# A change to a kernel

A Trainium2 kernel in raw Bass. Each change is traced through the code before it is run; then its result is given, and at the end why.

## The inputs

From the reference program:

~~~python
kernel_name = 'mk_decoder_preln_d4_seqx_r8_5da453'
~~~

The reference program's inputs, by name, type and shape:

~~~text
x: float32 [32, 128, 128]
ctx_1024: float32 [32, 128, 128]
mask_BxS2_ik0: int32 [32, 128]
mask_BxSxS2_fk0: float32 [32, 128, 128]
L0_attn_in_proj_w: float32 [800, 128]
L0_attn_conv_w: float32 [512, 4]
L0_attn_conv_b: float32 [512]
L0_attn_dt_bias: float32 [32]
L0_attn_A_log: float32 [32]
L0_attn_D_skip: float32 [32]
L0_attn_norm_w: float32 [256]
L0_attn_out_proj_w: float32 [128, 256]
L0_attn_ln_w: float32 [128]
L0_attn_ln_b: float32 [128]
L0_xattn_Wq1: float32 [128, 512]
L0_xattn_Wk1: float32 [128, 512]
L0_xattn_Wv1: float32 [128, 512]
L0_xattn_Wk2: float32 [128, 512]
L0_xattn_Wv2: float32 [128, 512]
L0_xattn_Wo: float32 [512, 128]
L0_xattn_bo: float32 [128]
L0_ffn_gate_w: float32 [16, 128]
L0_ffn_gate_bias: float32 [16]
L0_ffn_Wg: float32 [16, 64, 128]
L0_ffn_Wu: float32 [16, 64, 128]
L0_ffn_Wd: float32 [16, 128, 64]
L0_ffn_Ws_g: float32 [128, 128]
L0_ffn_Ws_u: float32 [128, 128]
L0_ffn_Ws_d: float32 [128, 128]
L1_attn_Wc_down: float32 [128, 64]
L1_attn_Wq_up: float32 [64, 128]
L1_attn_Wkv_up: float32 [64, 16]
L1_attn_Wc_proj: float32 [128, 128]
L1_xattn_Wq: float32 [128, 128]
L1_xattn_bq: float32 [128]
L1_xattn_Wk: float32 [128, 128]
L1_xattn_bk: float32 [128]
L1_xattn_Wv: float32 [128, 128]
L1_xattn_bv: float32 [128]
L1_xattn_Wo: float32 [128, 128]
L1_xattn_bo: float32 [128]
L1_ffn_rw1: float32 [128, 128]
L1_ffn_rb1: float32 [128]
L1_ffn_rw2: float32 [128, 8]
L1_ffn_rb2: float32 [8]
L1_ffn_ew1: float32 [8, 128, 256]
L1_ffn_eb1: float32 [8, 256]
L1_ffn_ew2: float32 [8, 256, 128]
L1_ffn_eb2: float32 [8, 128]
L2_attn_wq: float32 [128, 128]
L2_attn_bq: float32 [128]
L2_attn_wk: float32 [128, 128]
L2_attn_bk: float32 [128]
L2_attn_wv: float32 [128, 128]
L2_attn_bv: float32 [128]
L2_xattn_wq: float32 [128, 128]
L2_xattn_wk: float32 [128, 128]
L2_xattn_wv: float32 [128, 128]
L2_xattn_fc_w: float32 [128, 128]
L2_xattn_fc_b: float32 [128]
L2_xattn_rel_table: float32 [511, 16]
L2_ffn_Wr: float32 [128, 8]
L2_ffn_Wu: float32 [7, 128, 512]
L2_ffn_Wg: float32 [7, 128, 512]
L2_ffn_Wd: float32 [7, 512, 128]
L2_ffn_Wu_s: float32 [128, 512]
L2_ffn_Wg_s: float32 [128, 512]
L2_ffn_Wd_s: float32 [512, 128]
L3_attn_key_param: float32 [1, 32, 128]
L3_attn_Wq: float32 [128, 128]
L3_attn_bq: float32 [128]
L3_attn_Wk: float32 [128, 128]
L3_attn_bk: float32 [128]
L3_attn_Wv: float32 [128, 128]
L3_attn_bv: float32 [128]
L3_attn_Wo: float32 [128, 128]
L3_attn_bo: float32 [128]
L3_xattn_Wout: float32 [128, 128]
L3_xattn_bout: float32 [128]
L3_ffn_weight_q: int8 [128, 128]
L3_ffn_weight_scale: float32 [128]
L3_ffn_bias: float32 [128]
~~~

## The kernel

This version passes the check below. Parts that the changes do not touch are left out, as marked.

~~~python
import concourse.bass as bass
import concourse.mybir as mybir
import numpy as np
from contextlib import ExitStack
F32 = mybir.dt.float32
BF16 = mybir.dt.bfloat16
ALU = mybir.AluOpType
ACT = mybir.ActivationFunctionType
AX = mybir.AxisListType
NB = 32
T = 128
D = 128
GROUP = 4
NG = NB // GROUP
BANK = 512
# ... lines 16 to 26 left out
    def sbuf(self, name, shape, dtype=F32):
        return self.ctx.enter_context(self.nc.sbuf_tensor(f"{self.name}_{name}", shape, dtype, side=self.side))
# ... lines 29 to 48 left out
        per, order.n = order.n, 0
# ... lines 50 to 54 left out
def pipelined(eng, order, start, body, per=None):
    start()
    before = order.n if order is not None else 0
# ... lines 58 to 60 left out
        per = base - before if per is None else per
# ... lines 62 to 70 left out
def bcast(ap, shape, axis):
    return ap.unsqueeze(axis).broadcast_to(shape)
def layernorm_stats(nc, dve, order, x, i, stats, moments, pad, count=GROUP):
    for u in range(count):
        last = nc.vector.bn_stats(stats[:, u, :], x[:, i * count + u, :])
# ... lines 76 to 78 left out
        last = nc.vector.bn_aggr(moments[:, u, :], stats[:, u, :])
# ... lines 80 to 86 left out
        last = nc.vector.tensor_scalar(h[:, u, :], x[:, i * count + u, :], moments[:, u, 0:1], rstd[:, u:u + 1],
                                       ALU.subtract, ALU.mult)
    return last
HEADS = 16
HD = D // HEADS
HALF = HEADS // 2
UNITS = 2 * GROUP
QUAD = 32
OWN = 4 * (4 * QUAD + HD)
def attention16_biased(nc, name, x, const, w, at, ctx_t):
    scale = float(HD) ** -0.5
    UNITS16 = 2 * NB
    with ExitStack() as ctx:
        L = Layer(nc, ctx, name, at.side)
# ... lines 101 to 106 left out
        q_t = L.sbuf("q_t", [D, 2, GROUP * T])
# ... lines 108 to 111 left out
        spread = L.sbuf("spread", [D, 4, 4, T])
        bias = L.sbuf("bias", [T, HEADS, T])
# ... lines 114 to 134 left out
        scored = L.sem("scored")
# ... lines 136 to 138 left out
        turned = L.sem("turned")
# ... lines 140 to 148 left out
        TURN_H, QUERIES, KEYS, VALUES, PROJECT = 1, 2, 3, 4, 6
        with nc.Block() as block:
# ... lines 151 to 159 left out
            def _(pe):
# ... lines 161 to 167 left out
                        last = nc.tensor.transpose(p_misc[:, u * T:(u + 1) * T], h[:, u, :], const["ident"][:, :])
# ... lines 169 to 172 left out
                def keys(j):
# ... lines 174 to 188 left out
                def scores(g):
# ... lines 190 to 194 left out
                    for k in range(2):
                        strip = slice(QUAD * (2 * half + k), QUAD * (2 * half + k + 1))
                        last = nc.tensor.matmul(p_score[g % 2][:, k, :, :], q_t[strip, j % 2, u * T:(u + 1) * T],
                                                spread[strip, s % 4, :, :], start=True, stop=True)
                    last.then_inc(scored, 1)
                def transposes(g):
                    pe.wait_ge(expd, g + 1)
                    for bank in range(2):
                        if g >= 1:
                            pe.wait_ge(turned_out, 2 * g + bank - 1)
                        for k in range(4):
                            last = nc.tensor.transpose(p_trans[:, bank, k, :], probs[:, g % 4, 4 * bank + k, :],
                                                       const["ident"][:, :])
                        last.then_inc(turned, 1)
# ... lines 209 to 266 left out
            def _(act):
                act.wait_ge(at.loaded, at.count)
                def copy_h(j):
                    act.wait_ge(trans, j + 1)
                    nc.scalar.copy(h_t[:, :], p_misc[:, :]).then_inc(h_t_ready, 1)
                def copy_queries(j):
                    act.wait_ge(proj, j * 3 + 1)
                    nc.scalar.activation(q_t[:, j % 2, :], p_misc[:, :], ACT.Copy, scale=scale).then_inc(q_ready, 1)
                def copy_keys(j):
                    act.wait_ge(proj, j * 3 + 2)
                    nc.scalar.copy(k_t[:, j % 2, :], p_misc[:, :]).then_inc(k_ready, 1)
                def exponent(g):
                    act.wait_ge(topped, g + 1)
                    for k in range(HALF):
                        last = nc.scalar.activation(probs[:, g % 4, k, :], probs[:, g % 4, k, :], ACT.Exp,
                                                    bias=minus_top[:, g % 4, k:k + 1])
                    last.then_inc(expd, 1)
                def copy_turned(g):
                    if g >= 4:
                        act.wait_ge(weighed, g // 2 - 1)
                    for bank in range(2):
                        act.wait_ge(turned, 2 * g + bank + 1)
# ... lines 289 to 307 left out
            def _(dve):
# ... lines 309 to 323 left out
                def add_bias(g):
                    half = g % 2
                    dve.wait_ge(scored, g + 1)
                    if g >= 4:
                        dve.wait_ge(turned, 2 * (g - 3))
# ... lines 329 to 383 left out
            def _(pool):
                def norm_scale(j):
                    layernorm_rstd(nc, pool, stats_ready, j, const["minus_half"], moments, rstd).then_inc(rstd_ready, 1)
                def spread_keys(s):
                    j, u = divmod(s, GROUP)
                    pool.wait_ge(k_ready, j + 1)
                    if s >= 4:
                        pool.wait_ge(scored, 2 * s - 6)
# ... lines 392 to 401 left out
def attention16_turned(nc, name, x, const, w, at, ctx_t=None, latent=False, causal=False, key_mask=False,
                       qkv_bias=False, out_bias=False):
    scale = float(HD) ** -0.5
    with ExitStack() as ctx:
        L = Layer(nc, ctx, name, at.side)
# ... lines 407 to 413 left out
        q_t = L.sbuf("q_t", [D, 2, GROUP * T])
# ... lines 415 to 428 left out
        scaled_bq = L.sbuf("scaled_bq", [D, 1])
# ... lines 430 to 456 left out
        scored = L.sem("scored")
# ... lines 458 to 476 left out
        TURN_H, LATENT, QUERIES, KEYS, VALUES, PROJECT = 1, 2, 3, 4, 5, 7
        with nc.Block() as block:
# ... lines 479 to 488 left out
            def _(pe):
# ... lines 490 to 497 left out
                        last = nc.tensor.transpose(p_misc[:, u * T:(u + 1) * T], h[:, u, :], const["ident"][:, :])
# ... lines 499 to 505 left out
                def keys(j):
# ... lines 507 to 526 left out
                def scores(b):
# ... lines 528 to 533 left out
                    for i in range(4):
                        out, row = score_buffer(b, i // 2)[:, i % 2, :, :], slice(QUAD * i, QUAD * i + 1)
# ... lines 536 to 540 left out
                    for i in range(4):
                        nc.tensor.matmul(score_buffer(b, i // 2)[:, i % 2, :, :], q_t[strip_of(i), q, tokens(b)],
                                         spread_k[strip_of(i), b % 2, :, :], start=not masks, stop=True).then_inc(scored, 1)
                def turn_top(b):
                    pe.wait_ge(reduced, 2 * b + 2)
                    nc.tensor.transpose(score_buffer(b, 1)[:, 0, 0, :], top[:, b % 2, :, :].rearrange("p h d -> p (h d)"),
                                        const["ident"][:, :]).then_inc(top_turned, 1)
                def turned_scores(b):
                    q = b // GROUP % 2
                    pe.wait_ge(spread_q_ready, b + 1)
                    pe.wait_ge(spread_top_ready, b + 1)
                    if b >= 1:
                        pe.wait_ge(expd, 2 * b)
                    if b + 1 < NB:
                        pe.wait_ge(reduced, 2 * b + 3)
                    if causal:
                        for i in range(4):
                            nc.tensor.matmul(turned_buffer(b, i // 2)[:, i % 2, :, :], causal_b[:, :],
                                             bcast(ident_b[:, :], [T, 4, T], 1), start=True, stop=False)
                    for i in range(4):
                        nc.tensor.matmul(turned_buffer(b, i // 2)[:, i % 2, :, :], k_t[strip_of(i), q, tokens(b)],
                                         spread_q[strip_of(i), b % 2, :, :], start=not causal, stop=False)
                    for i in range(4):
                        nc.tensor.matmul(turned_buffer(b, i // 2)[:, i % 2, :, :], minus[strip_of(i), :],
                                         spread_top[strip_of(i), b % 2, :, :], start=False, stop=True).then_inc(shifted, 1)
# ... lines 566 to 616 left out
            def _(act):
                act.wait_ge(at.loaded, at.count)
                act.wait_ge(setup, 1)
                def copy_prepared(j, step):
                    if j >= NG:
                        return
                    if step == TURN_H:
                        act.wait_ge(trans, j + 1)
                        nc.scalar.copy(h_t[:, :], p_misc[:, :]).then_inc(h_t_ready, 1)
                    if step == LATENT and latent:
                        act.wait_ge(lat_done, j + 1)
                        nc.scalar.copy(lat_t[:, :], p_misc[0:64, :]).then_inc(lat_ready, 1)
                    if step == QUERIES:
# ... lines 630 to 633 left out
                        else:
                            nc.scalar.activation(q_t[:, j % 2, :], p_misc[:, :], ACT.Copy, scale=scale).then_inc(q_ready, 1)
                    if step == KEYS:
                        act.wait_ge(proj, j * 3 + 2)
                        if qkv_bias:
                            nc.scalar.activation(k_t[:, j % 2, :], p_misc[:, :], ACT.Identity, bias=w["bk"][:, 0:1]).then_inc(k_ready, 1)
                        else:
                            nc.scalar.copy(k_t[:, j % 2, :], p_misc[:, :]).then_inc(k_ready, 1)
                def exponentials(b):
                    if b >= 2:
                        act.wait_ge(weighed, b - 1)
                    for half in range(2):
                        act.wait_ge(shifted, 4 * b + 2 * half + 2)
                        bias = {"bias": mask_col[:, b:b + 1]} if key_mask else {}
# ... lines 648 to 661 left out
            def _(dve):
# ... lines 663 to 689 left out
                def reduce(b):
                    for half in range(2):
                        dve.wait_ge(scored, 4 * b + 2 * half + 2)
# ... lines 693 to 719 left out
                    nc.vector.tensor_copy(ident_b[:, :], const["ident"][:, :])
# ... lines 721 to 758 left out
            def _(pool):
                def norm_scale(j):
                    layernorm_rstd(nc, pool, stats_ready, j, const["minus_half"], moments, rstd).then_inc(rstd_ready, 1)
                def spread(b):
                    q = b // GROUP % 2
                    pool.wait_ge(k_ready, b // GROUP + 1)
                    if b >= 2:
                        pool.wait_ge(scored, 4 * b - 4)
# ... lines 767 to 788 left out
def attention8(nc, name, x, const, w, at, ctx_t):
    HEADS8, HD8, KEYS, BLOCKS = 8, 64, 2 * T, 4
    PER = 3 * BLOCKS
    with ExitStack() as ctx:
        L = Layer(nc, ctx, name, at.side)
# ... lines 794 to 800 left out
        q_t = L.sbuf("q_t", [T, 2, BLOCKS, GROUP * T])
        keys = L.sbuf("keys", [T, 2, BLOCKS, GROUP, KEYS])
# ... lines 803 to 819 left out
        scored = L.sem("scored")
# ... lines 821 to 859 left out
        with nc.Block() as block:
# ... lines 861 to 869 left out
            def _(pe):
# ... lines 871 to 880 left out
                        last = nc.tensor.transpose(out[:, u * T:(u + 1) * T], h[:, u, :], const["ident"][:, :])
# ... lines 882 to 896 left out
                def scores(g):
# ... lines 898 to 902 left out
                    for b in (2 * half, 2 * half + 1):
                        for odd in range(2):
                            rows = slice(HD8 * odd, HD8 * (odd + 1))
# ... lines 906 to 908 left out
                    last.then_inc(scored, 1)
                def transposes(g):
                    pe.wait_ge(scaled, g + 1)
                    for pair in range(2):
                        out = ring("probs", g, pair)
                        for k in range(4):
                            last = nc.tensor.transpose(out[:, k * T:(k + 1) * T],
                                                       probs[:, g % 2, 2 * pair + k // 2, (k % 2) * T:(k % 2 + 1) * T],
                                                       const["ident"][:, :])
                        last.then_inc(filled, 1)
# ... lines 919 to 974 left out
            def _(act):
# ... lines 976 to 980 left out
                def copy_h(j):
                    nc.scalar.copy(h_t[:, j % 2, :], ring("h", j)[:, :]).then_inc(evicted, 1)
# ... lines 983 to 1010 left out
                def copy_output(s):
                    if s >= 1:
                        act.wait_ge(added, s)
                    nc.scalar.copy(update[:, :], ring("out", s)[:, 0:D]).then_inc(evicted, 1)
# ... lines 1015 to 1044 left out
            def _(dve):
# ... lines 1046 to 1053 left out
                def find_top(g):
                    dve.wait_ge(scored, g + 1)
# ... lines 1056 to 1058 left out
                    nc.vector.tensor_reduce(minus_top[:, g % 2, :], s, AX.X, ALU.max, negate=True).then_inc(topped, 1)
# ... lines 1060 to 1114 left out
def experts(nc, name, x, const, w, at, kind):
    gated = kind == "groups"
    n_exp = 16 if gated else 8
    per = 1 if gated else 2
# ... lines 1119 to 1121 left out
    PAIRS, ROWS = NG // 2, 2 * GROUP
# ... lines 1123 to 1126 left out
    with ExitStack() as ctx:
        L = Layer(nc, ctx, name, at.side)
# ... lines 1129 to 1159 left out
        p_out = L.psum("p_out", [T, BANK])
# ... lines 1161 to 1176 left out
        spread = L.sem("spread")
# ... lines 1178 to 1195 left out
        with nc.Block() as block:
# ... lines 1197 to 1200 left out
            def _(pe):
# ... lines 1202 to 1208 left out
                        last = nc.tensor.transpose(p_misc[:, u * T:(u + 1) * T], h[:, g % 2, u, :], const["ident"][:, :])
# ... lines 1210 to 1216 left out
                def route_logits(j):
# ... lines 1218 to 1220 left out
                    for n in range(2):
                        source = h_t[:, (2 * j + n) % 4, :] if gated else r1[:, n, :]
                        for u in range(GROUP):
                            row = n * GROUP + u
# ... lines 1225 to 1227 left out
                def turn_weights(g):
# ... lines 1229 to 1233 left out
                    for u in range(GROUP):
                        row = g % 2 * GROUP + u
# ... lines 1236 to 1244 left out
                def gate_step(k):
# ... lines 1246 to 1256 left out
                    if e < n_weights and s % per == 0:
# ... lines 1258 to 1263 left out
                        nc.tensor.matmul(p_spread[n % 2][:, :], pick[:, e, :], parts[:, g % 4, :], start=True, stop=True)\
                            .then_inc(spread, 1)
# ... lines 1266 to 1320 left out
            def _(act):
                act.wait_ge(at.loaded, at.count)
                def copy_h(g):
                    act.wait_ge(trans, g + 1)
                    nc.scalar.copy(h_t[:, g % 4, :], p_misc[:, :]).then_inc(h_t_ready, 1)
                def route_first(g):
                    act.wait_ge(r1_done, g + 1)
                    nc.scalar.activation(r1[:, g % 2, :], p_misc[:, :], ACT.Silu, bias=w["rb1"][:, 0:1]).then_inc(r1_ready, 1)
# ... lines 1329 to 1336 left out
                def copy_parts(g):
# ... lines 1338 to 1340 left out
                    nc.scalar.copy(parts[:, g % 4, :], p_misc[:, :]).then_inc(parts_ready, 1)
                def copy_out(g):
# ... lines 1343 to 1345 left out
                    nc.scalar.copy(out_t[:, :], p_out[:, :]).then_inc(out_t_ready, 1)
# ... lines 1347 to 1354 left out
                for k in range(NS):
# ... lines 1356 to 1359 left out
                    bias = {} if gated else {"bias": w["eb1"][:, k % steps:k % steps + 1]}
                    nc.scalar.activation(act_out[:, k % 4, :], p_gate[k % 2][:, :], ACT.Silu, **bias).then_inc(acted, 1)
# ... lines 1362 to 1380 left out
            def _(dve):
# ... lines 1382 to 1500 left out
                for k in range(NS):
# ... lines 1502 to 1516 left out
                    if e < n_weights:
                        n = g * n_weights + e
                        dve.wait_ge(spread, n + 1)
# ... lines 1520 to 1551 left out
def experts_routed(nc, name, x, const, w, at):
# ... lines 1553 to 1555 left out
    TILES = (NB * T + ROUTED * (T - 1)) // T
    ROWS = TILES * T + NB * T
    NONE = TILES * T
    HB = NB // 2
# ... lines 1560 to 1562 left out
    with ExitStack() as ctx:
        L = Layer(nc, ctx, name, at.side)
# ... lines 1565 to 1582 left out
        earlier = L.sbuf("earlier", [T, NB, NE])
# ... lines 1584 to 1645 left out
        with nc.Block() as block:
# ... lines 1647 to 1666 left out
            def _(pe):
# ... lines 1668 to 1674 left out
                        last = nc.tensor.transpose(p_turn[j % 2][:, u * T:(u + 1) * T], h[:, j * GROUP + u, :], const["ident"][:, :])
# ... lines 1676 to 1712 left out
                        last = nc.tensor.transpose(p_turn[1][:, u * T:(u + 1) * T], out_t[:, u * T:(u + 1) * T], const["ident"][:, :])
# ... lines 1714 to 1732 left out
                def turn_tile(t):
# ... lines 1734 to 1738 left out
                    nc.tensor.transpose(p_turn[0][:, 0:T], tile_h[:, t % LOADS, :], const["ident"][:, :]).then_inc(tile_turned, 1)
# ... lines 1740 to 1780 left out
            def _(act):
                act.wait_ge(at.loaded, at.count)
                def copy_h(j):
                    act.wait_ge(trans, j + 1)
                    nc.scalar.copy(h_t[:, j, :], p_turn[j % 2][:, :]).then_inc(h_t_ready, 1)
# ... lines 1786 to 1789 left out
                def copy_out(j):
# ... lines 1791 to 1793 left out
                    nc.scalar.copy(out_t[:, :], p_turn[0][:, :]).then_inc(out_t_ready, 1)
                def copy_tile(t):
# ... lines 1796 to 1798 left out
                    nc.scalar.copy(tile_t[:, t % 2, :], p_turn[0][:, 0:T]).then_inc(tile_t_ready, 1)
                def copy_hidden(t):
# ... lines 1801 to 1803 left out
                    nc.scalar.copy(hidden_t[:, t % 2, :], p_turn[1][:, :]).then_inc(hidden_t_ready, 1)
# ... lines 1805 to 1835 left out
            def _(dve):
# ... lines 1837 to 1839 left out
                nc.vector.tensor_copy(before_b[:, :], w["before"][:, :])
# ... lines 1841 to 1852 left out
                def route_shift(half):
                    rows = slice(half * HB, (half + 1) * HB)
# ... lines 1855 to 1859 left out
                def route_pick(half):
                    rows = slice(half * HB, (half + 1) * HB)
# ... lines 1862 to 1864 left out
                    nc.vector.tensor_copy(hot_b[:, rows, :], hot[:, rows, :]).then_inc(hot_ready, 1)
# ... lines 1866 to 1980 left out
def attention1(nc, name, x, const, w, at, aps, cross):
    scale = 1.0 / 32.0 if cross else float(D) ** -0.5
    with ExitStack() as ctx:
        L = Layer(nc, ctx, name, at.side)
# ... lines 1985 to 1991 left out
        q_t = L.sbuf("q_t", [D, GROUP * T])
# ... lines 1993 to 2008 left out
        p_out = L.psum("p_out", [T, GROUP, D])
# ... lines 2010 to 2021 left out
        scored = L.sem("scored")
# ... lines 2023 to 2025 left out
        turned = L.sem("turned")
# ... lines 2027 to 2036 left out
        with nc.Block() as block:
            @block.sync
            def _(sp):
                def load_group(j, q):
                    group, columns = bass.ts(j, GROUP), bass.ts(j, GROUP * T)
                    if not isinstance(j, int) or j >= 2:
                        sp.wait_ge(scored, j - 1)
# ... lines 2044 to 2061 left out
            def _(pe):
# ... lines 2063 to 2066 left out
                        last = nc.tensor.transpose(p_misc[:, u * T:(u + 1) * T], h[:, u, :], const["ident"][:, :])
# ... lines 2068 to 2078 left out
                def scores(i, p):
# ... lines 2080 to 2085 left out
                    queries, keys = (h_t, k_t[:, p, :]) if cross else (q_t, k_t[:, 0, :])
# ... lines 2087 to 2089 left out
                    last.then_inc(scored, 1)
                def transposes(j, q):
                    if cross:
                        pe.wait_ge(masked, j + 1)
                    else:
                        pe.wait_ge(expd, j + 1)
                    for u in range(GROUP):
                        last = nc.tensor.transpose(p_trans[:, u * T:(u + 1) * T], probs[:, q, u, :], const["ident"][:, :])
                    last.then_inc(turned, 1)
# ... lines 2099 to 2114 left out
                        last = nc.tensor.transpose(p_q[:, u * T:(u + 1) * T], att[:, u, :], const["ident"][:, :])
# ... lines 2116 to 2142 left out
            def _(act):
                act.wait_ge(at.loaded, at.count)
                def copy_h(j):
                    act.wait_ge(trans, j + 1)
                    nc.scalar.copy(h_t[:, :], p_misc[:, :]).then_inc(h_t_ready, 1)
                def project(j):
# ... lines 2149 to 2151 left out
                    nc.scalar.activation(q_t[:, :], p_q[:, :], ACT.Identity, bias=w["bq"][:, 0:1]).then_inc(q_ready, 1)
                    act.wait_ge(proj, 3 * j + 2)
                    nc.scalar.activation(k_t[:, 0, :], p_k[:, :], ACT.Identity, bias=w["bk"][:, 0:1]).then_inc(k_ready, 1)
                def exponent(i, p):
                    act.wait_ge(shifted, i + 1)
                    nc.scalar.activation(probs[:, p, :, :], probs[:, p, :, :], ACT.Exp, scale=scale).then_inc(expd, 1)
                def copy_turned(j):
                    act.wait_ge(turned, j + 1)
                    nc.scalar.copy(probs_t[:, :], p_trans[:, :]).then_inc(turned_out, 1)
                def copy_att(j):
                    if cross:
                        act.wait_ge(att_turned, j + 1)
                        nc.scalar.copy(att_t[:, :], p_q[:, :]).then_inc(att_t_ready, 1)
# ... lines 2165 to 2181 left out
            def _(dve):
# ... lines 2183 to 2197 left out
                def shift(i, p):
                    dve.wait_ge(scored, i + 1)
# ... lines 2200 to 2202 left out
                def sums(i, p):
                    dve.wait_ge(expd, i + 1)
                    order.then(nc.vector.tensor_reduce(total[:, p, :], probs[:, p, :, :], AX.X, ALU.add))
# ... lines 2206 to 2210 left out
                def divide(j, q):
                    dve.wait_ge(weighed, j + 1)
                    dve.wait_ge(added, j + 1)
                    nc.vector.tensor_tensor(att[:, :, :], p_out[:, :, :], bcast(total[:, q, :], [T, GROUP, D], 2),
# ... lines 2215 to 2250 left out
def state_space(nc, name, x, const, w, at):
    NH, P8, NC = 32, 8, 4
    QH = 8
    QUAD = 32
# ... lines 2255 to 2257 left out
    TAPS = 4
    TILE = 64
    with ExitStack() as ctx:
        L = Layer(nc, ctx, name, at.side)
# ... lines 2262 to 2345 left out
        def group_at(g, step):
            i, off = divmod(g - step, NU)
            return i if off == 0 and 0 <= i < NG else None
# ... lines 2349 to 2352 left out
        with nc.Block() as block:
# ... lines 2354 to 2357 left out
            def _(pe):
# ... lines 2359 to 2363 left out
                def turn_h(k):
                    pe.wait_ge(normed, k + 1)
                    out = ring(slot_of(TURNED, k))
                    for u in range(GROUP):
                        last = nc.tensor.transpose(out[:, 0, u * T:(u + 1) * T], h[:, u, :], const["ident"][:, :])
# ... lines 2369 to 2407 left out
                def turn_x(k, b):
# ... lines 2409 to 2412 left out
                    for u in range(GROUP):
                        last = nc.tensor.transpose((p_b, p_a)[b][:, u * T:(u + 1) * T], conv[:, k % 2, b, u, :],
                                                   const["ident"][:, :])
                    last.then_inc(x_turned, 1)
                def segments(g):
# ... lines 2418 to 2424 left out
                    tile = lambda odd: slice(odd * TILE, (odd + 1) * TILE)
# ... lines 2426 to 2492 left out
            def _(act):
                act.wait_ge(at.w_first, 16 * FIRST_LOADS)
                nc.scalar.activation(neg_a[:, :], w["a_log"][:, :], ACT.Exp).then_inc(rates, 1)
                def copy_h(k):
                    slot = slot_of(TURNED, k)
                    act.wait_ge(filled, slot + 1)
                    nc.scalar.copy(h_t[:, :], p_ring[slot % 2][:, 0, :]).then_inc(evicted, 1)
                def norm_apply(k):
# ... lines 2501 to 2504 left out
                    for u in range(GROUP):
                        last = nc.scalar.activation(h[:, u, :], x[:, k * GROUP + u, :], ACT.Identity, bias=offset[:, u:u + 1],
                                                    scale=rstd[:, u:u + 1])
                    last.then_inc(normed, 1)
                def apply_output(i):
                    act.wait_ge(o_offset_ready, i + 1)
                    for u in range(GROUP):
                        last = nc.scalar.activation(o[:, u, :], o[:, u, :], ACT.Identity, bias=o_offset[:, u:u + 1],
                                                    scale=o_rstd[:, u:u + 1])
                    last.then_inc(o_ready, 1)
                def pad_block(k, c):
# ... lines 2516 to 2520 left out
                    nc.scalar.copy(padded[:, c, :, TAPS - 1:], source)
                    nc.scalar.activation(conv[:, k % 2, c, :, :], source, ACT.Identity, bias=w["conv_b"][:, c:c + 1],
                                         scale=w["conv_w"][:, c, TAPS - 1:TAPS]).then_inc(evicted, 1)
                def time_exp(k):
                    act.wait_ge(dt_in, k + 1)
                    nc.scalar.activation(dt_raw[:, :, :], dt_raw[:, :, :], ACT.Exp, scale=-1.0).then_inc(dt_exp, 1)
                def split_high(k):
                    act.wait_ge(cum_done, k + 1)
                    nc.scalar.copy(high[:, :], p_a[:, :]).then_inc(high_ready, 1)
# ... lines 2530 to 2570 left out
            def _(dve):
# ... lines 2572 to 2574 left out
                def constants():
# ... lines 2576 to 2582 left out
                    for b in range(2):
                        nc.vector.tensor_scalar(skip[:, b, :], const["ident"][:, :], w["d_skip"][:, b:b + 1], None, ALU.mult)
# ... lines 2585 to 2774 left out
def sparse_cross_quantized(nc, name, x, const, w, at, aps):
    S = 32
    ROWS = GROUP * HEADS
    LI = 16
    MAGIC = 12582912.0
    scale = float(HD) ** -0.5
    cross_scale = 1.0 / 32.0
    with ExitStack() as ctx:
        L = Layer(nc, ctx, name, at.side)
        stats = [L.sbuf(f"stats{n}", [T, GROUP, 6]) for n in range(3)]
        moments = [L.sbuf(f"moments{n}", [T, GROUP, 2]) for n in range(3)]
        pad = [L.sbuf(f"pad{n}", [T, 1]) for n in range(3)]
# ... lines 2787 to 2805 stand in the diff
        y_t = L.sbuf("y_t", [D, GROUP * T])
        ctx_k = L.sbuf("ctx_k", [D, 2, GROUP * T])
        ctx_v = L.sbuf("ctx_v", [T, 2, GROUP, D])
        drop = L.sbuf("drop", [T, 2, GROUP, T])
        probs = L.sbuf("probs", [T, GROUP, T])
# ... lines 2811 to 2823 left out
        p_hq = L.psum("p_hq", [T, BANK])
        p_out = L.psum("p_out", [T, GROUP, D])
        p_s = [L.psum(f"p_s{n}", [T, BANK]) for n in range(4)]
# ... lines 2827 to 2836 left out
        scored = L.sem("scored")
        z_ready = L.sem("z_ready")
        tau_ready = L.sem("tau_ready")
        tau_turned = L.sem("tau_turned")
        tau_t_ready = L.sem("tau_t_ready")
        turned = L.sem("turned")
# ... lines 2843 to 2880 left out
        SORTED = len(STEPS)
        SCAN, INVERSE, TAU = SORTED, SORTED + 1, SORTED + 2
        PERIOD = TAU + 1
        BEFORE, BEHIND, IN_CROSS, IN_QUANT = -12, TAU + 1, TAU + 13, TAU + 25
        FIRST, END = BEFORE, (NG - 1) * PERIOD + IN_QUANT + 10
        def group_at(g, step):
# ... lines 2887 to 2893 stand in the diff
                return blocks[:, :, 0:p], blocks[:, :, p:2 * p]
            inner = blocks[:, :, k:2 * p - k].rearrange("p b (m e) -> p b m e", e=2 * k)
            return inner[:, :, :, 0:k], inner[:, :, :, k:2 * k]
        def ends(t, p, k):
            return bass.AP(t.tensor, t.offset, [t.ap[0], [2 * p, ROWS * S // (2 * p)], [2 * p - k, 2], [1, k]])
# ... lines 2899 to 2901 left out
        with nc.Block() as block:
# ... lines 2903 to 2924 left out
            def _(pe):
                pe.wait_ge(at.loaded, at.count)
                nc.tensor.matmul(p_hq[:, 0:S], w["wk"][:, :], w["key_t"][:, :], start=True, stop=True)\
                    .then_inc(kv_done, 1)
                pe.wait_ge(kv_ready, 2)
                nc.tensor.matmul(p_hq[:, 0:D], k_rep[:, :, :], w["wv"][:, :], start=True, stop=True).then_inc(kv_done, 1)
                pe.wait_ge(kv_ready, 3)
                def turn_h(k):
                    pe.wait_ge(normed[SPARSE], k + 1)
                    for u in range(GROUP):
                        last = nc.tensor.transpose(p_hq[:, u * T:(u + 1) * T], h[SPARSE][:, u, :], const["ident"][:, :])
                    last.then_inc(h_turned[SPARSE], 1)
# ... lines 2937 to 2961 stand in the diff
                def project(k):
                    pe.wait_ge(o_of_ready, 4 * (k + 1))
                    for li in range(LI):
                        for hb in range(4):
                            rows = slice(32 * hb, 32 * hb + 32)
                            made = nc.tensor.matmul(p_s[hb][:, 0:T], w["wo"][rows, li, :], o_of[rows, :, li, :],
                                                    start=(li == 0), stop=(li == LI - 1))
                            if li == LI - 1:
                                made.then_inc(projected, 1)
                def turn_out(k):
                    pe.wait_ge(y_t_ready, 4 * (k + 1))
                    for u in range(GROUP):
                        last = nc.tensor.transpose(p_out[:, u, :], y_t[:, u * T:(u + 1) * T], const["ident"][:, :])
                    last.then_inc(out_done, 1)
                def cross_turn_h(k):
# ... lines 2977 to 2979 left out
                    for u in range(GROUP):
                        last = nc.tensor.transpose(p_cross[:, u * T:(u + 1) * T], h[CROSS][:, u, :], const["ident"][:, :])
# ... lines 2982 to 2989 left out
                def cross_transposes(k):
                    pe.wait_ge(cross_masked, k + 1)
                    for u in range(GROUP):
                        last = nc.tensor.transpose(p_cross[:, u * T:(u + 1) * T], probs[:, u, :], const["ident"][:, :])
# ... lines 2994 to 3001 left out
                def turn_att(k):
                    pe.wait_ge(cross_divided, k + 1)
                    for u in range(GROUP):
                        last = nc.tensor.transpose(p_cross[:, u * T:(u + 1) * T], att[:, u, :], const["ident"][:, :])
# ... lines 3006 to 3013 left out
                def turn_quant(k):
# ... lines 3015 to 3017 left out
                    for u in range(GROUP):
                        last = nc.tensor.transpose(p_quant[:, u * T:(u + 1) * T], q[:, u, :], const["ident"][:, :])
# ... lines 3020 to 3023 left out
                    pe.wait_ge(q8_t_ready, k + 1)
                    for u in range(GROUP):
                        last = nc.tensor.matmul(p_quant[:, u * D:(u + 1) * D], q8_t[:, u * T:(u + 1) * T], wq8[:, :],
                                                start=True, stop=True)
                    last.then_inc(quant_out, 1)
# ... lines 3029 to 3037 stand in the diff
                        project(k)
                    if (k := group_at(g, BEHIND + 10)) is not None:
                        turn_out(k)
                    if (k := group_at(g, BEFORE + 3)) is not None:
                        turn_h(k)
# ... lines 3043 to 3063 left out
            def _(act):
                act.wait_ge(kv_ready, 3)
                def norm_apply(layer, k):
                    act.wait_ge(offset_ready[layer], k + 1)
                    if k >= 1:
                        act.wait_ge(rounded if layer == QUANT else h_turned[layer], k)
                    for u in range(GROUP):
                        last = nc.scalar.activation(h[layer][:, u, :], x[:, k * GROUP + u, :], ACT.Identity,
                                                    bias=offset[layer][:, u:u + 1], scale=rstd[layer][:, u:u + 1])
# ... lines 3073 to 3079 stand in the diff
                def copy_weighed(k, b):
                    act.wait_ge(weighed, 4 * k + b + 1)
                    nc.scalar.copy(o_of[:, b, :, :].rearrange("p l t -> p t l"),
                                   p_s[b][:, :].rearrange("p (t l) -> p t l", l=LI)).then_inc(o_of_ready, 1)
                def copy_projected(k, hb):
                    act.wait_ge(projected, 4 * k + hb + 1)
                    nc.scalar.activation(
                        y_t[:, :].rearrange("p (u b q o) -> p b u q o", u=GROUP, b=4, q=4)[:, :, :, hb, :],
                        p_s[hb][:, 0:T].rearrange("p (b u o) -> p b u o", b=4, u=GROUP),
                        ACT.Identity, bias=w["bo"][:, 0:1]).then_inc(y_t_ready, 1)
                def copy_h(k):
                    act.wait_ge(h_turned[SPARSE], k + 1)
# ... lines 3092 to 3102 stand in the diff
                    src, dst = step_buffers(k, n)
                    act.wait_ge(stepped, len(KEEPS) * k + m + 1)
                    if m >= 1:
                        act.wait_ge(kept, len(KEEPS) * k + m)
                    nc.scalar.copy(ends(dst, half, gap), ends(src, half, gap)).then_inc(kept, 1)
                def cross_copy_h(k):
                    act.wait_ge(h_turned[CROSS], k + 1)
                    nc.scalar.copy(h_t[CROSS][:, :], p_cross[:, :]).then_inc(h_t_ready[CROSS], 1)
                def exponent(k):
# ... lines 3112 to 3114 left out
                    for u in range(GROUP):
                        last = nc.scalar.activation(probs[:, u, :], p_cross[:, u * T:(u + 1) * T], ACT.Exp, bias=minus_top[:, u:u + 1],
                                                    scale=cross_scale, accum_out=total[:, u:u + 1])
                    last.then_inc(cross_expd, 1)
                def cross_copy_turned(k):
                    act.wait_ge(cross_turned, k + 1)
                    nc.scalar.copy(probs_t[:, :], p_cross[:, :]).then_inc(cross_turned_out, 1)
                def divide(k):
# ... lines 3123 to 3126 left out
                    for u in range(GROUP):
                        last = nc.scalar.activation(att[:, u, :], p_cross[:, u * D:(u + 1) * D], ACT.Copy, scale=total[:, u:u + 1])
                    last.then_inc(cross_divided, 1)
                def copy_att(k):
                    act.wait_ge(att_turned, k + 1)
                    nc.scalar.copy(att_t[:, :], p_cross[:, :]).then_inc(att_t_ready, 1)
# ... lines 3133 to 3135 left out
                def copy_quant(k):
                    act.wait_ge(q_turned, k + 1)
                    nc.scalar.copy(q8_t[:, :], p_quant[:, :]).then_inc(q8_t_ready, 1)
                def scale_output(k):
# ... lines 3140 to 3142 left out
                    for u in range(GROUP):
                        last = nc.scalar.activation(out8[:, u, :], p_quant[:, u * D:(u + 1) * D], ACT.Copy, scale=scale8[:, u:u + 1])
                    last.then_inc(quant_scaled, 1)
                for g in range(FIRST, END):
                    for n in KEEPS:
                        if (k := group_at(g, n)) is not None:
                            keep_ends(k, n)
# ... lines 3150 to 3156 stand in the diff
                        if (k := group_at(g, BEHIND + 9 + b // 2)) is not None:
                            copy_projected(k, b)
                    if (k := group_at(g, BEFORE + 3)) is not None:
                        norm_apply(SPARSE, k)
                    if (k := group_at(g, BEFORE + 4)) is not None:
# ... lines 3162 to 3188 left out
            def _(dve):
# ... lines 3190 to 3196 left out
                def constants():
                    dve.wait_ge(at.loaded, at.count)
                    nc.vector.tensor_scalar(scaled_bq[:, :], w["bq"][:, :], scale, None, ALU.mult)
# ... lines 3200 to 3203 left out
                    dve.wait_ge(kv_done, 1)
                    order.then(nc.vector.tensor_scalar(k_t[:, :], p_hq[:, 0:S], w["bk"][:, 0:1], None, ALU.add))
                    nc.vector.tensor_copy(k_rep[:, :, :], bcast(k_t[:, :], [D, 4, S], 1)).then_inc(kv_ready, 1)
                    nc.vector.tensor_tensor(keys[:, :, :], bcast(k_t[:, :], [D, HEADS, S], 1),
                                            bcast(const["head_of"][:, :], [D, HEADS, S], 2), ALU.mult)
# ... lines 3209 to 3215 stand in the diff
                            vals_of[rows, :, 32 * hb:32 * hb + HD],
                            vals[rows, :].rearrange("p (b q e) -> p b q e", b=4, e=HD)[:, :, hb, :])
                    last.then_inc(kv_ready, 1)
                def sort(k, n):
                    if n == 0:
                        dve.wait_ge(z_ready, GROUP * (k + 1))
# ... lines 3222 to 3234 left out
                sums, ranked = step_buffers(0, SORTED - 1)
                def scan(k):
                    dve.wait_ge(kept, len(KEEPS) * (k + 1))
                    order.then(nc.vector.tensor_tensor_scan(flat(sums), flat(starts[:, :, :]), flat(ranked), 0.0, ALU.mult, ALU.add))
                def inverse():
# ... lines 3240 to 3246 stand in the diff
                    order.then(nc.vector.tensor_tensor(rows_of(k), rows_of(k), p_out[:, :, :], ALU.add))
                def cross_top(k):
                    dve.wait_ge(cross_scored, k + 1)
                    order.then(nc.vector.tensor_reduce(minus_top[:, :], by_token(p_cross[:, :]), AX.X, ALU.max, negate=True))
                    nc.vector.tensor_scalar(minus_top[:, :], minus_top[:, :], cross_scale, None, ALU.mult).then_inc(cross_topped, 1)
# ... lines 3252 to 3261 left out
                def largest(k):
                    dve.wait_ge(mag_ready, k + 1)
                    order.then(nc.vector.tensor_reduce(amax[:, :], mag[:, :, :], AX.X, ALU.max))
# ... lines 3265 to 3280 left out
                for g in range(FIRST, END):
# ... lines 3282 to 3290 left out
                    if (k := group_at(g, BEHIND + 11)) is not None:
# ... lines 3292 to 3353 left out
TABLE = [
    (0, "ident", "ident", 0, False),
# ... lines 3356 to 3450 left out
def lay_out(a):
# ... lines 3452 to 3454 left out
    o["ident"] = np.eye(T, dtype=np.float32)
# ... lines 3456 to 3458 left out
    o["head_of"] = c(np.repeat(np.eye(HEADS, dtype=np.float32), HD, axis=0))
# ... lines 3460 to 3464 left out
    o["l1_wk"] = np.tile(a["L1_attn_Wkv_up"][:, :HD], (1, HEADS))
    o["l1_wv"] = np.tile(a["L1_attn_Wkv_up"][:, HD:], (1, HEADS))
# ... lines 3467 to 3479 left out
    rows = lambda e: c((of_parts * np.pad(e, ((0, 32 - e.shape[0]), (0, 0), (0, 0)))[None]).reshape(T, *e.shape[1:]))
    o["pick8"] = rows(np.repeat(np.eye(8, dtype=np.float32)[:, :, None], T, axis=2))
    o["before"] = np.triu(np.ones((T, T), np.float32), 1)
    o["tile_no"] = np.arange(38, dtype=np.float32).reshape(1, 38)
    o["l0f_pick"] = rows(np.repeat(np.eye(16, dtype=np.float32), 64, axis=1).reshape(16, 8, T))
# ... lines 3485 to 3487 left out
        both = np.concatenate([a[f"L0_ffn_W{n}"].reshape(8, T, D), a[f"L0_ffn_{s}"][None]])
        o[f"l0f_w{n}"] = c(both.transpose(2, 0, 1))
    both = np.concatenate([a["L0_ffn_Wd"].transpose(0, 2, 1).reshape(8, T, D), a["L0_ffn_Ws_d"].T[None]])
# ... lines 3491 to 3498 left out
        both = np.concatenate([a[f"L2_ffn_W{n}"], a[f"L2_ffn_W{n}_s"][None]])
        o[f"l2f_w{n}"] = c(both.transpose(1, 0, 2).reshape(D, 32, T))
    both = np.concatenate([a["L2_ffn_Wd"], a["L2_ffn_Wd_s"][None]])
# ... lines 3502 to 3545 left out
CONST = ("ident", "minus_half", "head_of", "slot_of", "falling4", "falling8", "falling16")
def claim(nc, aps, ctx, layer, side, const):
    tiles, jobs = {}, []
    for of, key, name, parts, wide in TABLE:
# ... lines 3550 to 3561 left out
        jobs.append((t[tuple(slice(None) for _ in t.shape)], src))
    if layer == 7:
        tiles["rel"] = ctx.enter_context(nc.sbuf_tensor("w7_rel", [T, HEADS, T], F32, side=side))
        for head in range(HEADS):
            jobs.append((tiles["rel"][:, head, :], bass.AP(aps["rel_table"].tensor, head * 511 + 128, [[1, T], [1, T]])))
    return tiles, jobs
def build(nc, aps):
    with ExitStack() as ctx:
        x = ctx.enter_context(nc.sbuf_tensor("x_res", [T, NB, D], F32, side="left"))
        const = {}
# ... lines 3572 to 3580 left out
        def store(sp, i):
            if i is None:
                sp.wait_ge(done, 16 * NG)
            else:
                group = slice(i * GROUP, (i + 1) * GROUP)
# ... lines 3586 to 3588 left out
        tiles, jobs = {}, {}
        tiles[0], jobs[0] = claim(nc, aps, held[0], 0, sides[0], const)
# ... lines 3591 to 3606 left out
def kernel(**inputs):
# ... lines 3608 to 3610 left out
    used = {row[2] for row in TABLE} | {"x", "ctx_t", "ctx", "drop", "rel_table"}
# ... lines 3612 to 3614 left out
        array = np.ascontiguousarray(arrays[name])
# ... lines 3616 to 3621 left out
~~~

## The check

Each version is built for the chip and then run in the instruction-level simulator with its race detector on. The run must end, and the outputs must be finite and agree with the reference within bounds. A version can fail by a data race, a semaphore race, a deadlock, NaN or inf, wrong values, a read of memory that it has not written, or a refusal by the build. The simulator fills memory that was never written with NaN and refuses most reads of bytes that still belong to an earlier tile.

## Change 1, to the kernel above

~~~diff
--- before.py
+++ after.py
@@ -2787,19 +2787,19 @@
         rstd = [L.sbuf(f"rstd{n}", [T, GROUP]) for n in range(3)]
         h = [L.sbuf(f"h{n}", [T, GROUP, D]) for n in range(3)]
         h_t = [L.sbuf(f"h_t{n}", [D, GROUP * T]) for n in range(2)]
-        q_t = L.sbuf("q_t", [D, GROUP * T])
+        q_t = L.sbuf("q_t", [D, 2, GROUP * T])
         scaled_bq = L.sbuf("scaled_bq", [D, 1])
         k_t = L.sbuf("k_t", [D, S])
         k_rep = L.sbuf("k_rep", [D, 4, S])
         keys = L.sbuf("keys", [D, HEADS, S])
         vals = L.sbuf("vals", [T, D])
         vals_of = L.sbuf("vals_of", [T, 4, T])
-        z = L.sbuf("z", [T, 2, ROWS, S])
+        z = L.sbuf("z", [T, ROWS, S])
         srt = [L.sbuf(f"srt{n}", [T, ROWS, S]) for n in range(2)]
         starts = L.sbuf("starts", [T, ROWS, S])
-        minus_tau = L.sbuf("minus_tau", [T, 2, ROWS])
-        tau_t = L.sbuf("tau_t", [HEADS, GROUP * T])
-        spread = L.sbuf("spread", [HEADS, HEADS, S])
+        minus_tau = L.sbuf("minus_tau", [T, GROUP, 4, S])
+        tau_t = L.sbuf("tau_t", [T, GROUP * T])
+        spread = L.sbuf("spread", [T, 4, S])
         offset = [L.sbuf(f"offset{n}", [T, GROUP]) for n in range(3)]
         a_t = L.sbuf("a_t", [T, 4, GROUP * T])
         o_of = L.sbuf("o_of", [T, 4, LI, S])
@@ -2887,7 +2887,7 @@
             k, off = divmod(g - step, PERIOD)
             return k if off == 0 and 0 <= k < NG else None
         def step_buffers(k, n):
-            return (srt[(n - 1) % 2][:, :, :] if n else z[:, k % 2, :, :]), srt[n % 2][:, :, :]
+            return (srt[(n - 1) % 2][:, :, :] if n else z[:, :, :]), srt[n % 2][:, :, :]
         def pairs(t, p, k):
             blocks = t.rearrange("p r s -> p (r s)").rearrange("p (b e) -> p b e", e=2 * p)
             if k == p:
@@ -2937,25 +2937,30 @@
                 def queries(k):
                     pe.wait_ge(h_t_ready[SPARSE], k + 1)
                     nc.tensor.matmul(p_hq[:, :], w["wq"][:, :], h_t[SPARSE][:, :], start=True, stop=True).then_inc(proj, 1)
+                strip = lambda b: slice(32 * b, 32 * b + 32)
                 def scores(k):
                     pe.wait_ge(q_ready, k + 1)
-                    for u in range(GROUP):
-                        nc.tensor.matmul(p_s[u][:, :], q_t[:, u * T:(u + 1) * T], keys[:, :, :], start=True, stop=True)\
-                            .then_inc(scored, 1)
+                    for turn in range(4):
+                        for b in range(4):
+                            u = (b + turn) % GROUP
+                            made = nc.tensor.matmul(p_s[u][:, b * T:(b + 1) * T], q_t[strip(b), k % 2, u * T:(u + 1) * T],
+                                                    keys[strip(b), 4 * b:4 * b + 4, :], start=True, stop=True)
+                            if turn == 3:
+                                made.then_inc(scored, 1)
                 def turn_tau(k):
                     pe.wait_ge(tau_ready, k + 1)
                     for u in range(GROUP):
-                        last = nc.tensor.transpose(p_out[0:HEADS, u, :], minus_tau[:, k % 2, u * HEADS:(u + 1) * HEADS], const["ident"][:, :])
+                        last = nc.tensor.transpose(p_out[:, u, :], minus_tau[:, u, :, :], const["ident"][:, :])
                     last.then_inc(tau_turned, 1)
-                def transposes(k, b):
+                def turned_scores(k):
                     pe.wait_ge(tau_t_ready, k + 1)
                     pe.wait_ge(z_ready, GROUP * min(k + 2, NG))
-                    nc.tensor.matmul(p_s[b][:, :], spread[:, 4 * b:4 * b + 4, :], tau_t[:, :], start=True, stop=False)
-                    for u in range(GROUP):
-                        row = u * HEADS + 4 * b
-                        last = nc.tensor.matmul(p_s[b][:, u * T:(u + 1) * T], z[:, k % 2, row:row + 4, :], const["ident"][:, :],
-                                                start=False, stop=(u == GROUP - 1))
-                    last.then_inc(turned, 1)
+                    for b in range(4):
+                        nc.tensor.matmul(p_s[b][:, :], keys[strip(b), 4 * b:4 * b + 4, :], q_t[strip(b), k % 2, :],
+                                         start=True, stop=False)
+                    for b in range(4):
+                        nc.tensor.matmul(p_s[b][:, :], spread[strip(b), :, :], tau_t[strip(b), :], start=False, stop=True)\
+                            .then_inc(turned, 1)
                 def weigh(k, b):
                     pe.wait_ge(turned_out, 4 * k + b + 1)
                     nc.tensor.matmul(p_s[b][:, :], vals_of[:, b, :], a_t[:, b, :], start=True, stop=True).then_inc(weighed, 1)
@@ -3029,9 +3034,9 @@
                 for g in range(FIRST, END):
                     if (k := group_at(g, BEHIND)) is not None:
                         turn_tau(k)
+                    if (k := group_at(g, BEHIND + 1)) is not None:
+                        turned_scores(k)
                     for b in range(4):
-                        if (k := group_at(g, BEHIND + 1 + b)) is not None:
-                            transposes(k, b)
                         if (k := group_at(g, BEHIND + 3 + b)) is not None:
                             weigh(k, b)
                     if (k := group_at(g, BEHIND + 8)) is not None:
@@ -3073,7 +3078,7 @@
                     last.then_inc(normed[layer], 1)
                 def copy_tau(k):
                     act.wait_ge(tau_turned, k + 1)
-                    nc.scalar.copy(tau_t[:, :], p_out[0:HEADS, :, :]).then_inc(tau_t_ready, 1)
+                    nc.scalar.copy(tau_t[:, :], p_out[:, :, :]).then_inc(tau_t_ready, 1)
                 def clip_turned(k, b):
                     act.wait_ge(turned, 4 * k + b + 1)
                     nc.scalar.activation(a_t[:, b, :], p_s[b][:, :], ACT.Relu).then_inc(turned_out, 1)
@@ -3092,11 +3097,11 @@
                     nc.scalar.copy(h_t[SPARSE][:, :], p_hq[:, :]).then_inc(h_t_ready[SPARSE], 1)
                 def copy_queries(k):
                     act.wait_ge(proj, k + 1)
-                    nc.scalar.activation(q_t[:, :], p_hq[:, :], ACT.Identity, bias=scaled_bq[:, 0:1], scale=scale)\
+                    nc.scalar.activation(q_t[:, k % 2, :], p_hq[:, :], ACT.Identity, bias=scaled_bq[:, 0:1], scale=scale)\
                         .then_inc(q_ready, 1)
                 def copy_scores(k, u):
-                    act.wait_ge(scored, GROUP * k + u + 1)
-                    nc.scalar.copy(z[:, k % 2, u * HEADS:(u + 1) * HEADS, :], p_s[u][:, :]).then_inc(z_ready, 1)
+                    act.wait_ge(scored, 4 * (k + 1))
+                    nc.scalar.copy(z[:, u * HEADS:(u + 1) * HEADS, :], p_s[u][:, :]).then_inc(z_ready, 1)
                 def keep_ends(k, n):
                     m = KEEPS.index(n)
                     half, gap = STEPS[n]
@@ -3150,7 +3155,7 @@
                     if (k := group_at(g, BEHIND + 1)) is not None:
                         copy_tau(k)
                     for b in range(4):
-                        if (k := group_at(g, BEHIND + 2 + b)) is not None:
+                        if (k := group_at(g, BEHIND + 2 + b // 2)) is not None:
                             clip_turned(k, b)
                         if (k := group_at(g, BEHIND + 4 + b)) is not None:
                             copy_weighed(k, b)
@@ -3209,7 +3214,10 @@
                     order.then(nc.vector.memset(vals_of[:, :, :], 0.0))
                     dve.wait_ge(kv_done, 2)
                     order.then(nc.vector.tensor_tensor(vals[:, :], p_hq[:, 0:D], w["bv"][:, :], ALU.add))
-                    nc.vector.tensor_copy(spread[:, :, :], bcast(const["ident"][0:HEADS, 0:HEADS], [HEADS, HEADS, S], 2))
+                    nc.vector.memset(minus_tau[:, :, :, :].rearrange("p u b i -> p (u b i)"), 0.0)
+                    for b in range(4):
+                        rows = slice(32 * b, 32 * b + 32)
+                        nc.vector.tensor_copy(spread[rows, :, :], bcast(const["ident"][rows, 32 * b:32 * b + 4], [32, 4, S], 2))
                     for hb in range(4):
                         rows = slice(32 * hb, 32 * hb + 32)
                         last = nc.vector.tensor_copy(
@@ -3240,7 +3248,8 @@
                     order.then(nc.vector.scalar_tensor_tensor(ranked, sums, 1.0, bcast(w["inv"][:, :], [T, ROWS, S], 1),
                                                               ALU.subtract, ALU.mult))
                 def threshold(k):
-                    nc.vector.tensor_reduce(minus_tau[:, k % 2, :], ranked, AX.X, ALU.max, negate=True).then_inc(tau_ready, 1)
+                    nc.vector.tensor_reduce(minus_tau[:, :, :, 0:4].rearrange("p u b i -> p (u b) i"),
+                                            ranked.rearrange("p (n i) e -> p n i e", i=4), AX.X, ALU.max, negate=True).then_inc(tau_ready, 1)
                     dve.wait_ge(tau_ready, k + 1)
                 def add_output(k):
                     dve.wait_ge(out_done, k + 1)
~~~

### Trace

1. The diff, in order.
- `q_t` becomes `[D, 2, 512]`. `z` loses its second buffer. `minus_tau` becomes one `[T, GROUP, 4, S]` buffer, `tau_t` gets 128 partitions, and `spread` becomes `[T, 4, S]`.
- `step_buffers` reads the single `z`.
- `scores` becomes 16 matmuls with 32 rows each into `p_s[0..3]`; `scored` rises in turn 3 only.
- `turn_tau` transposes 128 columns per token block into `p_out`.
- `turned_scores` replaces `transposes`: it recomputes scores from `keys` and `q_t`, then adds tau through `spread`. All four banks are written at step BEHIND+1.
- `copy_tau`, `copy_queries` and `copy_scores` follow the shapes; `copy_scores` waits for `4 * (k + 1)`.
- `clip_turned` moves to BEHIND+2+b//2.
- `constants` zeroes `minus_tau` and builds the new `spread`. `threshold` writes columns 0:4 of each 32.

2. Space. `z` drops 8192 bytes per partition, `spread` drops 1536, `q_t` adds 2048 and `minus_tau` adds 2048 − 512 = 1536. `tau_t` stays at 2048. The total shrinks.

3. Score values. `keys` is `k_t` times `head_of`, and `head_of` repeats each head over 8 rows. Strip b holds rows 32b..32b+31, hence heads 4b..4b+3. For those heads every other row of `keys[:, head, :]` is zero, so the 32-row contraction loses nothing. The output `p_s[u][:, b*T:(b+1)*T]` is 4·32 = 128 columns in head order, which matches the `z[:, u * HEADS:(u + 1) * HEADS, :]` copy.

4. Coverage of the rotation. Turn 0 gives b→u 0,1,2,3; turn 1 gives 1,2,3,0; turn 2 gives 2,3,0,1; turn 3 gives 3,0,1,2. Each bank receives all four b. Every matmul has `start=True`, which clears the bank's bits but not its data. Nothing accumulates there afterwards, so finished columns survive.

5. Do different row tiles meet in one bank? Bank 1 gets strip 1 in turn 0 (second matmul) and strip 0 in turn 1 (fifth). Within a turn all banks differ, and a strip's second matmul follows its first. The Trainium skill's PSUM page warns that different row tiles may not write one bank at the same time. Its TensorE page says matmuls start and end in program order, yet successive tiles start only about 4 ns apart. Strip 0's second matmul could start as its first ends, a few ns before strip 1's first ends. No semaphore separates them. The rotation narrows the window but does not prove it shut; this stays a risk, on queue order alone.

6. `scored` counts. For k=0 the four increments come from the last matmul of each strip and the wait is 4; for k=1 it is 8; for k=NG−1=7 it is 32. The old total per group was also 4. All 16 matmuls precede or are the incrementing ones in completion order, so any `copy_scores` starts after the whole group.

7. Tau values. `ranked` is `[T, 64, 32]`; split as `(n i)` with i=4 it is `[T, 16, 4, 32]`, reduced to `[T, 16, 4]`. Row u·16+4b+i gives n = 4u+b. The output merges u (step 128) with b (step 32), and 4·32 = 128, so the merge is exact and lands at `minus_tau[t, u, b, i]`. The transpose gives `tau_t[32b+i, u*T+t]`. `spread[32b+r, i, s]` is `ident[32b+r, 32b+i]`, one only for r=i. The added term is therefore minus tau of head 4b+i, with the sign that the Relu needs.

8. Are the padding columns 4..31 written? `nc.vector.memset(minus_tau...)` in `constants` covers all 512 elements. `turn_tau` waits for `tau_ready`, which a later DVE instruction raises, and the `order.then` waits between separate the memset from `threshold`. No NaN reaches `tau_t`. `spread` is complete before the third `kv_ready`, and PE waits for 3.

9. Accumulation in `turned_scores`. Bank b gets `keys[strip(b)]` with `start=True` over 512 columns, then `spread[strip(b)]` with `start=False`. Both use the same strip and bank, and other starts touch other banks. Output rows are (i, s) and columns (u, t), as the removed z transposes gave. Each increment of `turned` is one bank in program order; `clip_turned` waits for 4k+b+1.

10. Are all four banks free at BEHIND+1? Removed transposes 1..3 ran later, so the earlier write needs its cover. `pe.wait_ge(z_ready, GROUP * min(k + 2, NG))` means 8 at k=0, 20 at k=3, 32 at k=6 and at k=7. So the next group's score copies from all four banks are finished. Up to k=6, old `projected` reads precede them on ACT; at k=7 they precede `copy_tau(7)`, whose `tau_t_ready` PE also waits for.

11. Reuse of `z`. Can `copy_scores(k+1)` overwrite `z` while `sort(k, 0)` reads? Its exact step is left out. `turn_h` sits at BEFORE+3, so the copies of k+1 come after PERIOD−9 counted from group k. `keep_ends(k, n)` makes ACT wait for `stepped` of group k, raised by DVE after step 0. A sort of 32 has 15 steps, PERIOD is 18, and early keeps fall well before step 9. The former late reader of `z`, `transposes`, is gone.

12. Reuse of `q_t` and `minus_tau`. `copy_queries(k+2)` comes near step 36−7; `turned_scores(k)` is at TAU+2 = 19, and ACT has by then waited for `turned` in `clip_turned(k)`. Slot k%2 is free. `threshold(k+1)` follows `add_output(k)` at TAU+12 against TAU+18, whose `out_done` comes after `turn_tau(k)` on PE. That orders the write after the read.

13. `clip_turned` moves. ACT takes b=0,1 at BEHIND+2 and b=2,3 at BEHIND+3; PE weighs b at BEHIND+3+b, after `turned_out`. ACT copies weighed b at BEHIND+4+b. No wait points forward. `a_t[:, b]` of the previous group was read before `weighed`, which ACT has waited for.

14. Operand rules. The `spread` copies start at 0, 32, 64, 96 with a single input in the same quadrant. `minus_tau[:, u, :, :]` enters `transpose` with three dims; elsewhere `top` is flattened first, while `k_rep[:, :, :]` is accepted as a three-dim stationary operand of a matmul. Contiguous steps describe 128 columns. Whether `transpose` checks rank is not printed, so a small build risk remains.

15. Weighing. Values, counts, reuse and space close. The riskiest access is the row-tiled write of one `p_s` bank by different strips, ordered by the PE queue and by the rotation `u = (b + turn) % GROUP`; the reads are closed by `act.wait_ge(scored, 4 * (k + 1))`. If it fails, a bank conflict there is likeliest, then a build refusal of the transpose operand. The forecast is a pass.

Verdict before the run: it passes the check (chance of passing: 70 in 100).

### Result

The version failed with a data race.

~~~text
PsumBankConflict: PSUM bank conflict (core 0): PE WRITE(l9_p_s1) and the earlier PE WRITE(l9_p_s1) both use PSUM bank 3, partitions 0-31, and nothing orders them: the earlier instruction is PE instruction #11281 and engine PE is only synchronized with PE instructions through #11279. PSUM collision: two Tensor Engine matmuls from different row tiles (stationary operands at SBUF partitions 32 and 0, tiling mode 32x128) write the same PSUM bank quadrant (partitions 0-127 and 0-127) without ordering. The PE array runs different row tiles of one tiling mode concurrently; on trn2 this is NRT error 1004 (PSUM_COLLISION) at 4 or more fp32 columns per matmul and silently wrong sums at 1-2 columns.
Prior Instruction I-30511 :  PE Matmult out=[dt.float32@l9_p_s1_set+128:[[512, 128], [1, 128]]] in=[dt.float32@l9_keys_set+16512:[[512, 32], [1, 128]], dt.float32@l9_q_t_set+32896:[[1024, 32], [1, 128]]] start_tensor_calc=True stop_tensor_calc=True tile_size=(32, 128) tile_position=(32, 0) 
Current Instruction I-30514 :  PE Matmult out=[dt.float32@l9_p_s1_set:[[512, 128], [1, 128]]] in=[dt.float32@l9_keys_set:[[512, 32], [1, 128]], dt.float32@l9_q_t_set+128:[[1024, 32], [1, 128]]] start_tensor_calc=True stop_tensor_calc=True tile_size=(32, 128) tile_position=(0, 0) 
~~~

## Trying a fix

Step 5 named this fault: in bank `l9_p_s1`, I-30511 is strip 1's turn-0 matmul (tile position 32) and I-30514 strip 0's turn-1 matmul (position 0). Queue order does not separate row tiles. A repair must bind each bank to one strip, as `turned_scores` and `project` do.

~~~diff
--- before.py
+++ after.py
@@ -2941,10 +2941,9 @@
                 def scores(k):
                     pe.wait_ge(q_ready, k + 1)
-                    for turn in range(4):
+                    for u in range(GROUP):
                         for b in range(4):
-                            u = (b + turn) % GROUP
-                            made = nc.tensor.matmul(p_s[u][:, b * T:(b + 1) * T], q_t[strip(b), k % 2, u * T:(u + 1) * T],
+                            made = nc.tensor.matmul(p_s[b][:, u * T:(u + 1) * T], q_t[strip(b), k % 2, u * T:(u + 1) * T],
                                                     keys[strip(b), 4 * b:4 * b + 4, :], start=True, stop=True)
-                            if turn == 3:
+                            if u == GROUP - 1:
                                 made.then_inc(scored, 1)
                 def turn_tau(k):
@@ -3100,7 +3099,8 @@
                     nc.scalar.activation(q_t[:, k % 2, :], p_hq[:, :], ACT.Identity, bias=scaled_bq[:, 0:1], scale=scale)\
                         .then_inc(q_ready, 1)
-                def copy_scores(k, u):
+                def copy_scores(k, b):
                     act.wait_ge(scored, 4 * (k + 1))
-                    nc.scalar.copy(z[:, u * HEADS:(u + 1) * HEADS, :], p_s[u][:, :]).then_inc(z_ready, 1)
+                    nc.scalar.copy(z[:, :, :].rearrange("p r s -> p (r s)").rearrange("p (u b e) -> p u b e", u=GROUP, b=4)[:, :, b, :],
+                                   p_s[b][:, :].rearrange("p (u e) -> p u e", u=GROUP)).then_inc(z_ready, 1)
                 def keep_ends(k, n):
                     m = KEEPS.index(n)
~~~

Bank b now receives only strip b, so no two row tiles meet in it. Each copy moves four blocks of 128 columns to `z` offsets u·512 + b·128, giving row u·16 + 4b + i as before. `scored` and `z_ready` still rise by four per group, and space is unchanged. The left-out call of `copy_scores` is likely positional and covers 0 to 3. A hidden second fault in the later `turned_scores` path remains the larger risk. Chance of passing: 86 in 100.

The patched version passed the check.

The run confirms the cure in the simulator, not on a chip. The 32-row split stays; the rotation goes. "A repair must bind each bank to one strip" is too strict: a semaphore wait between the conflicting writes would order them too. "Bank b now receives only strip b" holds for the strip matmuls; `weigh` also writes `p_s[b]`, over all rows. That the call of `copy_scores` is positional was a guess at a left-out line.

## Why change 1 failed

The deciding rule is in the message and the Trainium skill's PSUM page: different row tiles of one tiling mode must not write the same bank quadrant unordered, disjoint columns or not. Before the change each bank took one matmul over all 128 rows, so `scores` had no row tiles.

A chip is at risk too: the skill reports error 1004 measured at 4 or more columns, and here there are 128. This kernel's overlap on a chip was not run.

The trace in hindsight. Step 5 went wrong in its verdict. It noted "No semaphore separates them", then treated the case as a narrow time window, "a risk, on queue order alone", and step 15 called the access "ordered by the PE queue and by the rotation". The printed loop, with no wait inside it and four strips per bank, already decided the case on every schedule, since a check for missing order does not weigh timing.

The other doubt, the three-dim `transpose` operand in step 14, remains in the patched version and was accepted. Steps 6 and 9 hold.

To carry over. When a full-row matmul is split into row strips, list the strips that write each quadrant of each PSUM bank; two different strips of one tiling mode that write the same bank quadrant with neither a wait nor an explicit drain to order them are a fault, even with disjoint columns and a rotated issue order.
